# Pass 2: storage and ordering of the blur-update step buffer shared by the Vector engine and Pool

A Trainium2 kernel in raw Bass, reviewed for correctness before it was run.

## The reference

~~~python
import numpy as np
import jax
import jax.numpy as jnp
def _softmax(x, axis=-1):
    return jax.nn.softmax(x, axis=axis)
def _gelu(x):
    return jax.nn.gelu(x, approximate=True)
def _silu(x):
    return jax.nn.silu(x)
def _sigmoid(x):
    return jax.nn.sigmoid(x)
def _layernorm(x, axis=-1, eps=1e-5):
    m = jnp.mean(x, axis=axis, keepdims=True)
    v = jnp.var(x, axis=axis, keepdims=True)
    return (x - m) / jnp.sqrt(v + eps)
def _scatter_add(tgt, idx, src, axis=0):
    return tgt.at[idx].add(src)
def _segment_sum(src, seg, n):
    return jax.ops.segment_sum(src, seg, n)
kernel_name = 'mk_conv_preact_d4_conv_nchw8_8ea6ff'
def setup_inputs(seed: int = 0):
    np.random.seed(seed)
    _w = jnp.asarray
    def _rec_inputs():
        import jax
        import jax.numpy as jnp
        _gk = jax.random.key(seed)
        x = -0.0003929 + 0.9999 * jax.random.normal(jax.random.fold_in(_gk, 1), (8192, 8, 16, 16), jnp.float32)
        return x
    x = _rec_inputs()
    def _L0_conv_setup():
        import jax, jax.numpy as jnp
        import numpy as np
        def tt_matvec(cores, x):
            sin = [c.shape[2] for c in cores]
            sout = [c.shape[1] for c in cores]
            d = len(cores)
            batch_shape = x.shape[:-d]
            b = int(np.prod(batch_shape)) if batch_shape else 1
            M_rest = int(np.prod(sin[1:])) if d > 1 else 1
            z = x.reshape(b, 1, sin[0], M_rest, 1)
            Np = 1
            for k, c in enumerate(cores):
                z = jnp.einsum('bpmqr,rnms->bpnqs', z, c)
                Np *= sout[k]
                q = z.shape[3]
                s = z.shape[4]
                if k + 1 < d:
                    m_next = sin[k + 1]
                    z = z.reshape(b, Np, m_next, q // m_next, s)
            return z.reshape(batch_shape + tuple(sout))
        key = jax.random.key(seed)
        k = jax.random.split(key, 5)
        size_in = [8, 16, 16]
        size_out = [8, 16, 16]
        rank = [1, 8, 8, 1]
        B = 8192
        var = 2.0 / float(np.prod(size_in))
        scale = np.float32(var ** (1.0 / (2 * len(size_in))))
        x = jax.random.normal(k[0], (B, 8, 16, 16), dtype=jnp.float32)
        core0 = jax.random.normal(k[1], (rank[0], size_out[0], size_in[0], rank[1]), dtype=jnp.float32) * scale
        core1 = jax.random.normal(k[2], (rank[1], size_out[1], size_in[1], rank[2]), dtype=jnp.float32) * scale
        core2 = jax.random.normal(k[3], (rank[2], size_out[2], size_in[2], rank[3]), dtype=jnp.float32) * scale
        bias = jax.random.normal(k[4], tuple(size_out), dtype=jnp.float32) * 0.01
        return {'x': x, 'core0': core0, 'core1': core1, 'core2': core2, 'bias': bias}
    _L0_conv_all = _L0_conv_setup()
    _L0_conv_in = {k: v for k, v in _L0_conv_all.items() if k in ('core0', 'core1', 'core2', 'bias', )}
    del _L0_conv_all
    def _L1_conv_setup():
        import jax, jax.numpy as jnp
        from jax import lax
        import numpy as np
        B, C_IN, C_OUT, K, PAD, H, W = (16, 8, 8, 3, 1, 512, 512)
        EPS = 1e-05
        key = jax.random.key(seed)
        k1, k2, k3 = jax.random.split(key, 3)
        x = jax.random.normal(k1, (B, C_IN, H, W), dtype=jnp.float32)
        lin_w = jax.random.normal(k2, (C_IN, C_OUT, K * K), dtype=jnp.float32) * 0.05
        lin_b = jax.random.normal(k3, (C_IN, C_OUT), dtype=jnp.float32) * 0.05
        gamma = jnp.ones((C_OUT,), dtype=jnp.float32)
        beta = jnp.zeros((C_OUT,), dtype=jnp.float32)
        return {'x': x, 'lin_w': lin_w, 'lin_b': lin_b, 'gamma': gamma, 'beta': beta}
    _L1_conv_all = _L1_conv_setup()
    _L1_conv_in = {k: v for k, v in _L1_conv_all.items() if k in ('lin_w', 'lin_b', 'gamma', 'beta', )}
    del _L1_conv_all
    def _L2_conv_setup():
        import jax, jax.numpy as jnp
        import numpy as np
        K = 7
        SIGMA = 1.5
        THRESHOLD = 0.5
        NUM_ITERS = 2
        PAD = K // 2
        def _gaussian_kernel():
            coords = jnp.arange(K, dtype=jnp.float32) - (K - 1) / 2.0
            g = jnp.exp(-(coords[:, None] ** 2 + coords[None, :] ** 2) / (2.0 * SIGMA ** 2))
            return g / g.sum()
        key = jax.random.key(seed)
        x = jax.random.uniform(key, (8, 8, 512, 512), dtype=jnp.float32)
        return {'x': x}
    _L2_conv_all = _L2_conv_setup()
    _L2_conv_in = {k: v for k, v in _L2_conv_all.items() if k in ()}
    del _L2_conv_all
    def _L3_conv_setup():
        import jax, jax.numpy as jnp
        from jax import lax
        import numpy as np
        B, C_IN, C_OUT, K, PAD, H, W = (16, 8, 8, 3, 1, 512, 512)
        EPS = 1e-05
        key = jax.random.key(seed)
        k1, k2, k3 = jax.random.split(key, 3)
        x = jax.random.normal(k1, (B, C_IN, H, W), dtype=jnp.float32)
        lin_w = jax.random.normal(k2, (C_IN, C_OUT, K * K), dtype=jnp.float32) * 0.05
        lin_b = jax.random.normal(k3, (C_IN, C_OUT), dtype=jnp.float32) * 0.05
        gamma = jnp.ones((C_OUT,), dtype=jnp.float32)
        beta = jnp.zeros((C_OUT,), dtype=jnp.float32)
        return {'x': x, 'lin_w': lin_w, 'lin_b': lin_b, 'gamma': gamma, 'beta': beta}
    _L3_conv_all = _L3_conv_setup()
    _L3_conv_in = {k: v for k, v in _L3_conv_all.items() if k in ('lin_w', 'lin_b', 'gamma', 'beta', )}
    del _L3_conv_all
    return {
        "x": x,
        "L0_conv_core0": _L0_conv_in["core0"],
        "L0_conv_core1": _L0_conv_in["core1"],
        "L0_conv_core2": _L0_conv_in["core2"],
        "L0_conv_bias": _L0_conv_in["bias"],
        "L1_conv_lin_w": _L1_conv_in["lin_w"],
        "L1_conv_lin_b": _L1_conv_in["lin_b"],
        "L1_conv_gamma": _L1_conv_in["gamma"],
        "L1_conv_beta": _L1_conv_in["beta"],
        "L3_conv_lin_w": _L3_conv_in["lin_w"],
        "L3_conv_lin_b": _L3_conv_in["lin_b"],
        "L3_conv_gamma": _L3_conv_in["gamma"],
        "L3_conv_beta": _L3_conv_in["beta"],
    }
def reference(x, L0_conv_core0, L0_conv_core1, L0_conv_core2, L0_conv_bias, L1_conv_lin_w, L1_conv_lin_b, L1_conv_gamma, L1_conv_beta, L3_conv_lin_w, L3_conv_lin_b, L3_conv_gamma, L3_conv_beta):
    import jax
    import jax.numpy as jnp
    def _L0_conv_ref(x, core0, core1, core2, bias):
        import jax, jax.numpy as jnp
        import numpy as np
        def tt_matvec(cores, x):
            sin = [c.shape[2] for c in cores]
            sout = [c.shape[1] for c in cores]
            d = len(cores)
            batch_shape = x.shape[:-d]
            b = int(np.prod(batch_shape)) if batch_shape else 1
            M_rest = int(np.prod(sin[1:])) if d > 1 else 1
            z = x.reshape(b, 1, sin[0], M_rest, 1)
            Np = 1
            for k, c in enumerate(cores):
                z = jnp.einsum('bpmqr,rnms->bpnqs', z, c)
                Np *= sout[k]
                q = z.shape[3]
                s = z.shape[4]
                if k + 1 < d:
                    m_next = sin[k + 1]
                    z = z.reshape(b, Np, m_next, q // m_next, s)
            return z.reshape(batch_shape + tuple(sout))
        return tt_matvec([core0, core1, core2], x) + bias
    def _L1_conv_ref(x, lin_w, lin_b, gamma, beta):
        import jax, jax.numpy as jnp
        from jax import lax
        import numpy as np
        B, C_IN, C_OUT, K, PAD, H, W = (16, 8, 8, 3, 1, 512, 512)
        EPS = 1e-05
        c_in, c_out, kk = lin_w.shape
        k = int(round(kk ** 0.5))
        kernel = jnp.transpose(lin_w, (1, 0, 2)).reshape(c_out, c_in, k, k)
        bias = lin_b.sum(axis=0)
        y = lax.conv_general_dilated(x, kernel, window_strides=(1, 1), padding=[(PAD, PAD), (PAD, PAD)], dimension_numbers=('NCHW', 'OIHW', 'NCHW'))
        y = y + bias[None, :, None, None]
        mean = y.mean(axis=(0, 2, 3), keepdims=True)
        var = y.var(axis=(0, 2, 3), keepdims=True)
        y_hat = (y - mean) * lax.rsqrt(var + EPS)
        out = gamma[None, :, None, None] * y_hat + beta[None, :, None, None]
        return jax.nn.relu(out)
    def _L2_conv_ref(x):
        import jax, jax.numpy as jnp
        import numpy as np
        K = 7
        SIGMA = 1.5
        THRESHOLD = 0.5
        NUM_ITERS = 2
        PAD = K // 2
        def _gaussian_kernel():
            coords = jnp.arange(K, dtype=jnp.float32) - (K - 1) / 2.0
            g = jnp.exp(-(coords[:, None] ** 2 + coords[None, :] ** 2) / (2.0 * SIGMA ** 2))
            return g / g.sum()
        B, C, H, W = x.shape
        g = _gaussian_kernel().astype(x.dtype)
        kern = jnp.broadcast_to(g[None, None], (C, 1, K, K))
        def blur(m):
            return jax.lax.conv_general_dilated(m, kern, window_strides=(1, 1), padding=[(PAD, PAD), (PAD, PAD)], dimension_numbers=('NCHW', 'OIHW', 'NCHW'), feature_group_count=C)
        mask = jnp.clip(x, 0.0, 1.0)
        for _ in range(NUM_ITERS):
            filtered = blur(mask)
            local_mean_sq = blur(mask * mask)
            local_var = jnp.maximum(local_mean_sq - filtered * filtered, 0.0)
            edge_weight = jnp.exp(-local_var * 10.0)
            mask = edge_weight * filtered + (1.0 - edge_weight) * mask
        return (mask > THRESHOLD).astype(x.dtype)
    def _L3_conv_ref(x, lin_w, lin_b, gamma, beta):
        import jax, jax.numpy as jnp
        from jax import lax
        import numpy as np
        B, C_IN, C_OUT, K, PAD, H, W = (16, 8, 8, 3, 1, 512, 512)
        EPS = 1e-05
        c_in, c_out, kk = lin_w.shape
        k = int(round(kk ** 0.5))
        kernel = jnp.transpose(lin_w, (1, 0, 2)).reshape(c_out, c_in, k, k)
        bias = lin_b.sum(axis=0)
        y = lax.conv_general_dilated(x, kernel, window_strides=(1, 1), padding=[(PAD, PAD), (PAD, PAD)], dimension_numbers=('NCHW', 'OIHW', 'NCHW'))
        y = y + bias[None, :, None, None]
        mean = y.mean(axis=(0, 2, 3), keepdims=True)
        var = y.var(axis=(0, 2, 3), keepdims=True)
        y_hat = (y - mean) * lax.rsqrt(var + EPS)
        out = gamma[None, :, None, None] * y_hat + beta[None, :, None, None]
        return jax.nn.relu(out)
    def _gn(v, G=4, eps=1e-5):
        B_, C_, H_, W_ = v.shape
        g = v.reshape(B_, G, C_ // G, H_, W_)
        m = jnp.mean(g, axis=(2, 3, 4), keepdims=True)
        s = jnp.var(g, axis=(2, 3, 4), keepdims=True)
        return ((g - m) / jnp.sqrt(s + eps)).reshape(v.shape)
    def _ln_c(v, eps=1e-6):
        m = jnp.mean(v, axis=1, keepdims=True)
        s = jnp.var(v, axis=1, keepdims=True)
        return (v - m) / jnp.sqrt(s + eps)
    def _ln_t(v, eps=1e-5):
        m = jnp.mean(v, axis=-1, keepdims=True)
        s = jnp.var(v, axis=-1, keepdims=True)
        return (v - m) / jnp.sqrt(s + eps)
    def _to_tokens(v):
        B_, C_, H_, W_ = v.shape
        return v.reshape(B_, C_, H_ * W_).transpose(0, 2, 1)
    def _from_tokens(t, like):
        B_, C_, H_, W_ = like.shape
        return t.transpose(0, 2, 1).reshape(B_, C_, H_, W_)
    x = x + _L0_conv_ref(_gn(x), L0_conv_core0, L0_conv_core1, L0_conv_core2, L0_conv_bias)
    x = x + _L1_conv_ref(_gn(x), L1_conv_lin_w, L1_conv_lin_b, L1_conv_gamma, L1_conv_beta)
    x = x + _L2_conv_ref(_gn(x))
    x = x + _L3_conv_ref(_gn(x), L3_conv_lin_w, L3_conv_lin_b, L3_conv_gamma, L3_conv_beta)
    return x
_drawn_inputs = setup_inputs
def setup_inputs(seed=0):
    import zlib
    import numpy as np
    out = dict(_drawn_inputs(seed))
    spreads = {'L1_conv_gamma': (1.0, 0.6),
     'L1_conv_beta': (0.0, 0.8),
     'L3_conv_gamma': (1.0, 0.6),
     'L3_conv_beta': (0.0, 0.8)}
    factors = {'L0_conv_bias': 61.324, 'L1_conv_lin_b': 64.0, 'L3_conv_lin_b': 64.0}
    for name, (base, spread) in spreads.items():
        noise = np.random.default_rng([zlib.crc32(name.encode()), seed]).standard_normal(out[name].shape)
        drawn = base * np.exp(spread * noise) if base else spread * noise
        out[name] = jnp.asarray(drawn.astype(out[name].dtype))
    for name, factor in factors.items():
        out[name] = (out[name] * factor).astype(out[name].dtype)
    return out
~~~

## The kernel before

This version failed with a data race:

~~~text
RaceCondition: Single-core race (core 0)
WRITE(p2_step) without proper synchronization with prior op READ(p2_step) which is Pool instruction #743, but this WRITE is only synchronized with Pool instructions through #742.
Prior Instruction I-4965 :  PL TensorTensor wait:S[p2_step]>=5 out=[dt.float32@p2_mask_set:[[4096, 128], [1, 512]]] in=[dt.float32@p2_mask_set:[[4096, 128], [1, 512]], dt.float32@p2_step_set:[[2048, 128], [1, 512]]] op=AluOpType.add  update:S[p2_mask]++1
Current Instruction I-10986 : DVE TensorScalarPtr wait:S[p2_fsq]>=9 out=[dt.float32@p2_step_set:[[2048, 128], [1, 512]]] in=[dt.float32@p2_f0_set:[[512, 128], [1, 512]], 0.00390625, dt.float32@p2_mask_set+2048:[[4096, 128], [1, 512]]] op0=AluOpType.mult reverse0=False op1=AluOpType.subtract reverse1=False apply_transpose=False is_tensor_scalar_addr=False is_scalar_tensor_tensor=True is_tensor_tensor_scan=False negate_second_output=False  update:S[p2_diff]++1
~~~

Parts that the change does not touch are left out, as marked.

~~~python
import concourse.bass as bass
from concourse import mybir
from contextlib import ExitStack
F32 = mybir.dt.float32
F16 = mybir.dt.float16
ALU = mybir.AluOpType
ACT = mybir.ActivationFunctionType
P = 128
C, H, W = 8, 16, 16
HW = H * W
FEAT = C * HW
CH = C * H
GROUPS = 4
GF = FEAT // GROUPS
BLOCKS = FEAT // P
BANK = 512
RANK = 8
GN_EPS = 1e-5
BN_EPS = 1e-5
TT_SCALE = 64.0
CONV_SCALE = 64.0
BLUR_SCALE = 256.0
STAT = 6
TAPS = 9
class Tile:
# ... lines 26 to 33 left out
    def place(self, ring):
        return self.base % ring
def need(engine, semaphore, value):
    if not isinstance(value, int) or value > 0:
        engine.wait_ge(semaphore, value)
# ... lines 39 to 51 left out
def conv_steps(n):
    for w_in in range(max(0, 4 * n - 1), min(W, 4 * n + 5)):
        j0 = max(0, 4 * n - (w_in - 1))
        j1 = min(3, 4 * n + 4 - (w_in - 1))
        yield w_in, j0, j1
def blocks_of(ap):
    return ap.rearrange("b (k w) -> b k w", w=W)
def build_tt_matrix(nc, core0, core1, core2, diag8, w_hi, w_lo):
    half = H // 2
    k = RANK * half
    with ExitStack() as ctx:
        c0 = ctx.enter_context(nc.sbuf_tensor("tt_c0", [RANK, C, C], F32))
        c1 = ctx.enter_context(nc.sbuf_tensor("tt_c1", [RANK, H, H, RANK], F32))
        c2 = ctx.enter_context(nc.sbuf_tensor("tt_c2", [k, W, W], F32))
        dg = ctx.enter_context(nc.sbuf_tensor("tt_diag", [k, half], F32))
        a = ctx.enter_context(nc.sbuf_tensor("tt_a", [k, 2, C, C, H], F32))
        d = ctx.enter_context(nc.sbuf_tensor("tt_d", [k, W, half, W], F32))
        ps = [ctx.enter_context(nc.psum_tensor(f"tt_ps{i}", [P, BANK], F32)) for i in range(8)]
        cores_in = ctx.enter_context(nc.semaphore("tt_cores_in"))
        diag_in = ctx.enter_context(nc.semaphore("tt_diag_in"))
        a_banks = ctx.enter_context(nc.semaphore("tt_a_banks"))
        a_done = ctx.enter_context(nc.semaphore("tt_a_done"))
        d_done = ctx.enter_context(nc.semaphore("tt_d_done"))
        w_bank = ctx.enter_context(nc.semaphore("tt_w_bank"))
        hi_done = ctx.enter_context(nc.semaphore("tt_hi_done"))
        lo_done = ctx.enter_context(nc.semaphore("tt_lo_done"))
# ... lines 78 to 115 left out
        def _(dve):
            dve.wait_ge(diag_in, 16 * (half + 1))
            dve.tensor_tensor(d[:], c2[:].unsqueeze(2).broadcast_to([k, W, half, W]),
                              dg[:].unsqueeze(1).unsqueeze(3).broadcast_to([k, W, half, W]), ALU.mult).then_inc(d_done, 1)
            for mh in range(2):
                for g in range(2):
# ... lines 122 to 124 left out
            for i, (n2, mh, q) in enumerate(steps):
                dve.wait_ge(hi_done, i + 1)
                dve.scalar_tensor_tensor(place(w_lo, n2, mh, q), ps[i % 8][:].rearrange("p (m n) -> p m n", m=4),
                                         TT_SCALE, place(w_hi, n2, mh, q), ALU.mult, ALU.subtract).then_inc(lo_done, 1)
def build_conv_matrix(nc, layer, lin_w, shift, c_hi, c_lo):
    with (
        nc.sbuf_tensor(f"{layer}_cv_w", [CH, C, 3, 3], F32) as w,
        nc.sbuf_tensor(f"{layer}_cv_shift", [CH, 3, H], F32) as sh,
        nc.sbuf_tensor(f"{layer}_cv_sum", [CH, 3, C, H], F32) as total,
        nc.sbuf_tensor(f"{layer}_cv_part", [CH, 3, C, H], F32) as part,
        nc.semaphore(f"{layer}_cv_in") as cv_in,
        nc.semaphore(f"{layer}_cv_step") as cv_step,
        nc.Block() as block,
    ):
# ... lines 139 to 145 left out
        def _(dve):
            done = 0
            def tap(out, kh, j):
                return dve.tensor_tensor(out[:, j], w[:, :, kh, 2 - j].unsqueeze(2).broadcast_to([CH, C, H]),
                                         sh[:, kh].unsqueeze(1).broadcast_to([CH, C, H]), ALU.mult)
            dve.wait_ge(cv_in, 16 * (C + 1))
            for kh in range(3):
# ... lines 153 to 155 left out
                if kh:
                    dve.wait_ge(cv_step, done)
                    dve.tensor_tensor(total[:], total[:], part[:], ALU.add).then_inc(cv_step, 1)
                    done += 1
                    dve.wait_ge(cv_step, done)
            flat = total[:].rearrange("p j c h -> p (j c h)")
            dve.tensor_scalar(c_hi, flat, CONV_SCALE, None, ALU.mult).then_inc(cv_step, 1)
            done += 1
            dve.wait_ge(cv_step, done)
            dve.scalar_tensor_tensor(c_lo, flat, CONV_SCALE, c_hi, ALU.mult, ALU.subtract).then_inc(cv_step, 1)
def build_blur_matrix(nc, blur, b_hi, b_lo, ident, ident16):
    with (
        nc.sbuf_tensor("bl_f", [P, 2 * HW], F32) as f,
        nc.semaphore("bl_in") as bl_in,
        nc.semaphore("bl_hi") as bl_hi,
        nc.semaphore("bl_lo") as bl_lo,
        nc.Block() as block,
    ):
# ... lines 174 to 177 left out
        def _(dve):
            dve.wait_ge(bl_in, 16)
            dve.tensor_scalar(b_hi, f[:], BLUR_SCALE, None, ALU.mult).then_inc(bl_hi, 1)
            dve.wait_ge(bl_hi, 1)
            dve.scalar_tensor_tensor(b_lo, f[:], BLUR_SCALE, b_hi, ALU.mult, ALU.subtract).then_inc(bl_lo, 1)
            dve.tensor_copy(ident16, ident).then_inc(bl_lo, 1)
def batch_norm_factors(nc, layer, tiles, stats, lin_b, gamma, beta, factor, offset):
    with ExitStack() as ctx:
        all_stats = ctx.enter_context(nc.sbuf_tensor(f"{layer}_bn_all", [P, tiles, C, STAT], F32))
        mv = ctx.enter_context(nc.sbuf_tensor(f"{layer}_bn_mv", [P, C, 2], F32))
        ones = ctx.enter_context(nc.sbuf_tensor(f"{layer}_bn_ones", [P, P], F32))
        mean = ctx.enter_context(nc.sbuf_tensor(f"{layer}_bn_mean", [P, C], F32))
        dev = ctx.enter_context(nc.sbuf_tensor(f"{layer}_bn_dev", [P, C], F32))
        bias = ctx.enter_context(nc.sbuf_tensor(f"{layer}_bn_bias", [P, C], F32))
        lb = ctx.enter_context(nc.sbuf_tensor(f"{layer}_bn_lin_b", [P, C, C], F32))
        gm = ctx.enter_context(nc.sbuf_tensor(f"{layer}_bn_gamma", [P, C], F32))
        bt = ctx.enter_context(nc.sbuf_tensor(f"{layer}_bn_beta", [P, C], F32))
        root = ctx.enter_context(nc.sbuf_tensor(f"{layer}_bn_root", [P, C], F32))
        power = ctx.enter_context(nc.sbuf_tensor(f"{layer}_bn_power", [P, C], F32))
        ps = ctx.enter_context(nc.psum_tensor(f"{layer}_bn_ps", [P, 2, BANK], F32))
        bn_in = ctx.enter_context(nc.semaphore(f"{layer}_bn_in"))
        ones_done = ctx.enter_context(nc.semaphore(f"{layer}_bn_ones_done"))
        means = ctx.enter_context(nc.semaphore(f"{layer}_bn_means"))
        mean_sum = ctx.enter_context(nc.semaphore(f"{layer}_bn_mean_sum"))
        spread = ctx.enter_context(nc.semaphore(f"{layer}_bn_spread"))
        var_sum = ctx.enter_context(nc.semaphore(f"{layer}_bn_var_sum"))
        var_ready = ctx.enter_context(nc.semaphore(f"{layer}_bn_var"))
        root_done = ctx.enter_context(nc.semaphore(f"{layer}_bn_root_done"))
        step = ctx.enter_context(nc.semaphore(f"{layer}_bn_step"))
# ... lines 207 to 228 left out
        def _(dve):
            done = 0
            def then_wait(instruction):
                nonlocal done
                instruction.then_inc(step, 1)
                done += 1
                dve.wait_ge(step, done)
            dve.wait_ge(bn_in, 64)
            for c in range(C):
                last = dve.bn_aggr(mv[:, c, :], all_stats[:, :, c, :])
            then_wait(last)
            dve.tensor_copy(mean[:], mv[:, :, 0]).then_inc(means, 1)
            then_wait(dve.tensor_reduce(bias[:], lb[:].rearrange("p i o -> p o i"), mybir.AxisListType.X, ALU.add))
            dve.wait_ge(mean_sum, 1)
            then_wait(dve.tensor_copy(mean[:], ps[:, 0, 0:C]))
            then_wait(dve.tensor_tensor(dev[:], mv[:, :, 0], mean[:], ALU.subtract))
            then_wait(dve.tensor_tensor(dev[:], dev[:], dev[:], ALU.mult))
            dve.tensor_tensor(dev[:], dev[:], mv[:, :, 1], ALU.add).then_inc(spread, 1)
            dve.wait_ge(var_sum, 1)
            dve.tensor_scalar(dev[:], ps[:, 1, 0:C], BN_EPS, None, ALU.add).then_inc(var_ready, 1)
            dve.wait_ge(root_done, 2)
            then_wait(dve.tensor_tensor(factor, gm[:], root[:], ALU.mult))
            then_wait(dve.tensor_tensor(mean[:], mean[:], bias[:], ALU.add))
            then_wait(dve.tensor_tensor(bias[:], bias[:], mean[:], ALU.subtract))
            then_wait(dve.tensor_tensor(bias[:], bias[:], factor, ALU.mult))
            then_wait(dve.tensor_tensor(offset, bias[:], bt[:], ALU.add))
def pass_1(nc, tiles, x, tt_bias, w_hi, w_lo, c_hi, c_lo, ident, x1_out_d, y1_out_d, stats_d):
    with ExitStack() as ctx:
        def sb(name, shape, dt=F32):
            return ctx.enter_context(nc.sbuf_tensor(name, shape, dt))
        def sem(name):
            return ctx.enter_context(nc.semaphore(name))
# ... lines 261 to 281 left out
        tt_ps = [ctx.enter_context(nc.psum_tensor(f"p1_tt{i}", [P, BANK], F32)) for i in range(2)]
        cv_ps = [ctx.enter_context(nc.psum_tensor(f"p1_cv{i}", [P, BANK], F32)) for i in range(2)]
        tr_ps = [ctx.enter_context(nc.psum_tensor(f"p1_tr{i}", [P, BANK], F32)) for i in range(4)]
# ... lines 285 to 334 left out
        def _(pool):
# ... lines 336 to 339 left out
            def root_x(t):
                pool.wait_ge(x_moments, t.times(1, 1))
                pool.tensor_tensor(x_var[:], x_mv[:, :, 1], eps[:], ALU.add).then_inc(x_vared, 1)
                pool.wait_ge(x_vared, t.times(1, 1))
                pool.tensor_tensor(x_rstd[:], x_var[:], power[:], ALU.pow).then_inc(x_rooted, 1)
            def root_x1(t, g):
                pool.wait_ge(x1_moments, t.times(4, g + 1))
                pool.tensor_tensor(x1_var[:, g:g + 1], x1_mv[:, g, 1:2], eps[:, g:g + 1], ALU.add).then_inc(x1_vared, 1)
                pool.wait_ge(x1_vared, t.times(4, g + 1))
                pool.tensor_tensor(x1_rstd[:, g:g + 1], x1_var[:, g:g + 1], power[:, g:g + 1], ALU.pow).then_inc(x1_rooted, 1)
            def slot(t):
# ... lines 351 to 356 left out
                if nxt:
                    pool.wait_ge(xhat_done, t.times(1, 2))
                    pool.tensor_tensor(xs[:, (t + 1).place(2)], xs[:, (t + 1).place(2)], bias[:], ALU.add).then_inc(x_biased, 1)
                if cur:
                    root_x1(t, 3)
# ... lines 362 to 365 left out
        def _(pe):
            def transposes(out, source, free_sem, free, done):
                for j in range(4):
                    need(pe, free_sem, free(j))
                    for k in range(4 * j, 4 * j + 4):
                        last = nc.tensor.transpose(out[j][:, P * (k % 4):P * (k % 4) + P], source(k), ident)
                    last.then_inc(done, 1)
            def tt(t, n):
                need(pe, x1_done, t.times(4, n - 1))
                for k in range(BLOCKS):
                    if n == 0 and k % 4 == 0:
# ... lines 377 to 381 left out
            def slot(t):
# ... lines 383 to 390 left out
                if cur:
# ... lines 392 to 394 left out
                    for n in range(4):
                        need(pe, y1_done, t.times(4, n - 1))
                        steps = list(conv_steps(n))
                        for i, (w_in, j0, j1) in enumerate(steps):
# ... lines 399 to 408 left out
        def _(act):
            def slot(t):
# ... lines 411 to 416 left out
                if cur:
                    for j in range(4):
                        act.wait_ge(tr1, t.times(4, j + 1))
                        act.activation(x1T_hi[:, 4 * j:4 * j + 4, :], tr_ps[j][:].rearrange("p (k b) -> p k b", k=4),
                                       ACT.Copy).then_inc(tr1_hi, 1)
                    need(act, y1_stored, t.times(16))
                    need(act, y1_stats, t.times(1))
                    for n in range(4):
                        act.wait_ge(conv_done, t.times(4, n + 1))
# ... lines 426 to 429 left out
        def _(dve):
# ... lines 431 to 438 left out
            def norm_x(t):
                dve.wait_ge(x_rooted, t.times(1, 1))
                need(dve, tr0, t.times(4))
                for g in range(GROUPS):
                    last = dve.tensor_scalar(group(xhat[:], g), group(xs[:, t.place(2)], g), x_mv[:, g, 0:1],
                                             x_rstd[:, g:g + 1], ALU.subtract, ALU.mult)
                last.then_inc(xhat_done, 1)
            def residual(t, g):
                if g == 0:
                    dve.wait_ge(x_biased, t.times(1, 1))
                    need(dve, x1_stored, t.times(16))
                dve.wait_ge(tt_done, t.times(4, g + 1))
                dve.scalar_tensor_tensor(group(x1[:], g), tt_ps[g % 2][:], 1.0 / TT_SCALE, group(xs[:, t.place(2)], g),
                                         ALU.mult, ALU.add).then_inc(x1_done, 1)
                dve.wait_ge(x1_done, t.times(4, g + 1))
                dve.bn_stats(x1_st[:, g, :], group(x1[:], g))
                dve.drain()
                dve.bn_aggr(x1_mv[:, g, :], x1_st[:, g, :]).then_inc(x1_moments, 1)
            def norm_x1(t, g):
                dve.wait_ge(x1_rooted, t.times(4, g + 1))
                if g == 0:
                    need(dve, tr1, t.times(4))
                dve.tensor_scalar(group(x1hat[:], g), group(x1[:], g), x1_mv[:, g, 0:1], x1_rstd[:, g:g + 1],
                                  ALU.subtract, ALU.mult).then_inc(x1hat_done, 1)
            def low(t, j, lo, hi, hi_done, lo_done):
                dve.wait_ge(hi_done, t.times(4, j + 1))
                dve.tensor_tensor(lo[:, 4 * j:4 * j + 4, :], tr_ps[j][:].rearrange("p (k b) -> p k b", k=4),
                                  hi[:, 4 * j:4 * j + 4, :], ALU.subtract).then_inc(lo_done, 1)
            def slot(t):
                cur, nxt = exists(t, tiles), exists(t + 1, tiles)
# ... lines 469 to 491 left out
                if cur:
                    dve.wait_ge(y1_done, t.times(4, 4))
                    need(dve, st_stored, t.times(16))
                    for c in range(C):
                        last = dve.bn_stats(y_st[:, c, :], y1[:, :, H * c:H * c + H])
                    last.then_inc(y1_stats, 1)
            slots(dve, slot, -1, 1, tiles - 3, tiles - 1)
def pass_2(nc, tiles, x1_d, y1_d, factor, offset, b_hi, b_lo, c_hi, c_lo, ident, ident16, x3_d, y3_d, stats_d):
    CG = C // 2
    UNIT = CG * P
    with ExitStack() as ctx:
        def sb(name, shape, dt=F32):
            return ctx.enter_context(nc.sbuf_tensor(name, shape, dt))
        def sem(name):
            return ctx.enter_context(nc.semaphore(name))
        def pair(name):
            return [sem(f"{name}0"), sem(f"{name}1")]
        xs = sb("p2_x", [P, 4, FEAT])
        ys = sb("p2_y", [P, 2, W, CH])
        relu = sb("p2_relu", [P, FEAT])
        xhat = sb("p2_xhat", [P, FEAT])
        x3 = sb("p2_x3", [P, FEAT])
        x3hat = sb("p2_x3hat", [P, FEAT])
        mask = sb("p2_mask", [P, 2, 2, C, P])
        m_hi, m_lo = sb("p2_m_hi", [P, 2, 2, C, P], F16), sb("p2_m_lo", [P, 2, 2, C, P], F16)
        q_hi, q_lo = sb("p2_q_hi", [P, 2, 2, C, P], F16), sb("p2_q_lo", [P, 2, 2, C, P], F16)
        sq = sb("p2_sq", [P, 2, C, P])
        fsq = sb("p2_fsq", [P, 4, UNIT])
        var = sb("p2_var", [P, 4, UNIT])
        weight = sb("p2_weight", [P, 4, UNIT])
        step = sb("p2_step", [P, 4, UNIT])
        over = sb("p2_over", [P, 2, C, P], F16)
        x3T_hi, x3T_lo = sb("p2_x3T_hi", [P, W, P], F16), sb("p2_x3T_lo", [P, W, P], F16)
        y3 = sb("p2_y3", [P, W, CH])
        y_st = sb("p2_y_st", [P, C, STAT])
        st = [sb(f"p2_st{i}", [P, GROUPS, STAT]) for i in range(2)]
        mv = [sb(f"p2_mv{i}", [P, GROUPS, 2]) for i in range(2)]
        ve = [sb(f"p2_ve{i}", [P, GROUPS]) for i in range(2)]
        rstd = [sb(f"p2_rstd{i}", [P, GROUPS]) for i in range(2)]
        nmean = [sb(f"p2_nmean{i}", [P, GROUPS]) for i in range(2)]
        shift = [sb(f"p2_shift{i}", [P, GROUPS]) for i in range(2)]
        power = sb("p2_power", [P, GROUPS])
        eps = sb("p2_eps", [P, GROUPS])
        minus = sb("p2_minus", [P, GROUPS])
        def banks(name, dt=F32):
            return [ctx.enter_context(nc.psum_tensor(f"p2_{name}{i}", [P, 2048 // (4 if dt == F32 else 2)], dt)) for i in range(2)]
        f_ps, q_ps = banks("f"), banks("q")
        ps = banks("a") + banks("b")
        ps = ps[2:] + ps[:2]
        rows_ps = [bank[:].bitcast(F16) for bank in ps[2:]]
        x_in = [sem(f"p2_x_in{i}") for i in range(4)]
        y_in = pair("p2_y_in")
        power_set = sem("p2_power_set")
        relu_done = sem("p2_relu_done")
        x2_done = sem("p2_x2_done")
        moments, negated, vared = pair("p2_moments"), pair("p2_negated"), pair("p2_vared")
        powered, rooted = pair("p2_powered"), pair("p2_rooted")
        xhat_done = sem("p2_xhat_done")
        tr_mask = sem("p2_tr_mask")
        mask_in = sem("p2_mask_in")
        m_hi_done, sq_done, q_hi_done = pair("p2_m_hi"), pair("p2_sq"), pair("p2_q_hi")
        m_lo_done, q_lo_done = pair("p2_m_lo"), pair("p2_q_lo")
        f_done, q_done = sem("p2_f"), sem("p2_q")
        fsq_done, var_done, diff_done = sem("p2_fsq"), sem("p2_var"), sem("p2_diff")
        weight_done, step_done, mask_done = sem("p2_weight"), sem("p2_step"), sem("p2_mask")
        over_done = sem("p2_over")
        tr_over = sem("p2_tr_over")
# ... lines 559 to 574 left out
        def _(sp):
            sp.dma_start(xs[:, 0], x1_d[0]).then_inc(x_in[0], 16)
            sp.dma_start(ys[:, 0].rearrange("p w k -> p (w k)"), y1_d[0]).then_inc(y_in[0], 16)
            def slot(t):
                f = t + 3
                if exists(f, tiles):
                    need(sp, relu_done, t.times(1, 2))
                    sp.dma_start(ys[:, f.place(2)].rearrange("p w k -> p (w k)"), y1_d[f.times(1)]).then_inc(y_in[f.place(2)], 16)
                if exists(t - 1, tiles):
# ... lines 584 to 587 left out
                    sp.dma_start(x3_d[t.times(1, -1)], x3[:]).then_inc(x3_stored, 16)
                if exists(t - 2, tiles):
                    sp.wait_ge(y3_done, t.times(4, -4))
                    sp.dma_start(y3_d[t.times(1, -2)], y3[:].rearrange("p w k -> p (w k)")).then_inc(y3_stored, 16)
                    sp.wait_ge(y3_stats, t.times(1, -1))
                    sp.dma_start(stats_d[t.times(1, -2)], y_st[:].rearrange("p c s -> p (c s)")).then_inc(st_stored, 16)
            slots(sp, slot, -2, 3, tiles - 4, tiles + 1)
            sp.wait_ge(x3_stored, 16 * tiles)
            sp.wait_ge(y3_stored, 16 * tiles)
            sp.wait_ge(st_stored, 16 * tiles)
        @block.gpsimd
        def _(pool):
            pool.memset(power[:], -0.5).then_inc(power_set, 1)
            pool.memset(eps[:], GN_EPS).then_inc(power_set, 1)
            pool.memset(minus[:], -1.0).then_inc(power_set, 1)
            pool.wait_ge(power_set, 3)
            def root(t, i):
                pool.wait_ge(moments[i], t.times(1, 1))
                pool.tensor_tensor(ve[i][:], mv[i][:, :, 1], eps[:], ALU.add).then_inc(vared[i], 1)
                pool.tensor_tensor(nmean[i][:], mv[i][:, :, 0], minus[:], ALU.mult).then_inc(negated[i], 1)
                pool.wait_ge(vared[i], t.times(1, 1))
                pool.tensor_tensor(rstd[i][:], ve[i][:], power[:], ALU.pow).then_inc(powered[i], 1)
                pool.wait_ge(negated[i], t.times(1, 1))
                pool.wait_ge(powered[i], t.times(1, 1))
                pool.tensor_tensor(shift[i][:], nmean[i][:], rstd[i][:], ALU.mult).then_inc(rooted[i], 1)
            def update(t, it, cg):
                for o in range(2):
                    u = 4 * it + 2 * cg + o
                    m = flat(part(mask, t.place(2), cg, o))
                    pool.wait_ge(step_done, t.times(8, u + 1))
                    pool.tensor_tensor(m, m, step[:, u % 4, :], ALU.add).then_inc(mask_done, 1)
            def lows(t, it, cg):
                pool.wait_ge(m_hi_done[it], t.times(2, cg + 1))
                pool.tensor_tensor(part(m_lo, it, cg), part(mask, t.place(2), cg), part(m_hi, it, cg), ALU.subtract).then_inc(m_lo_done[it], 1)
                pool.wait_ge(q_hi_done[it], t.times(2, cg + 1))
                pool.tensor_tensor(part(q_lo, it, cg), sq[:, :, CG * cg:CG * cg + CG, :], part(q_hi, it, cg), ALU.subtract).then_inc(q_lo_done[it], 1)
            def slot(t):
                cur, nxt, prv, far = (exists(t + k, tiles) for k in (0, 1, -1, 2))
                f = t + 2
                if cur:
                    update(t, 0, 0)
                    lows(t, 1, 0)
                    update(t, 0, 1)
                if prv:
                    root(t - 1, 1)
                if cur:
                    lows(t, 1, 1)
                if nxt:
                    lows(t + 1, 0, 0)
                if far:
                    pool.wait_ge(relu_done, f.times(1, 1))
                    pool.wait_ge(x_in[f.place(4)], loaded(f, 4))
                    pool.tensor_tensor(xs[:, f.place(4)], xs[:, f.place(4)], relu[:], ALU.add).then_inc(x2_done, 1)
                if cur:
                    update(t, 1, 0)
                    update(t, 1, 1)
                if nxt:
                    lows(t + 1, 0, 1)
                if far:
                    root(f, 0)
            slots(pool, slot, -2, 3, tiles - 4, tiles + 1)
        @block.tensor
        def _(pe):
            def unit(t, it, cg, o):
                u = 4 * it + 2 * cg + o
                blocks = [(h, v) for v in range(3) for h in range(2)]
                need(pe, fsq_done, t.times(8, u - 1))
                need(pe, diff_done, t.times(8, u - 1))
                for bank, hi, lo, hi_done, lo_done, done in ((f_ps, m_hi, m_lo, m_hi_done, m_lo_done, f_done),
                                                           (q_ps, q_hi, q_lo, q_hi_done, q_lo_done, q_done)):
                    if done is q_done:
                        need(pe, var_done, t.times(8, u - 1))
                    pe.wait_ge(hi_done[it], t.times(2, cg + 1))
                    for h, v in blocks:
# ... lines 662 to 667 left out
            def slot(t):
# ... lines 669 to 683 left out
                if nxt:
                    pe.wait_ge(xhat_done, t.times(1, 2))
                    for j in range(4):
# ... lines 687 to 690 left out
                        else:
                            need(pe, mask_in, t.times(4, j + 1))
                        cg, half = j // 2, j % 2
                        for k in range(CG):
# ... lines 695 to 731 left out
        def _(act):
            def fsquare(t, it, cg, o):
                u = 4 * it + 2 * cg + o
                act.wait_ge(f_done, t.times(8, u + 1))
                need(act, var_done, t.times(8, u - 3))
                act.activation(fsq[:, u % 4, :], f_ps[o][:], ACT.Square, scale=1.0 / BLUR_SCALE).then_inc(fsq_done, 1)
            def weigh(t, it, cg, o):
                u = 4 * it + 2 * cg + o
                act.wait_ge(var_done, t.times(8, u + 1))
                need(act, step_done, t.times(8, u - 3))
                act.activation(weight[:, u % 4, :], var[:, u % 4, :], ACT.Exp, scale=-10.0).then_inc(weight_done, 1)
            def highs(t, it, cg):
                if it:
                    act.wait_ge(mask_done, t.times(8, 2 * cg + 2))
                    need(act, q_done, t.times(8, 2 * cg - 2))
                else:
                    act.wait_ge(mask_in, t.times(4, 2 * cg + 2))
                    need(act, q_done, t.times(8, 2 * cg - 6))
                act.activation(part(m_hi, it, cg), part(mask, t.place(2), cg), ACT.Copy).then_inc(m_hi_done[it], 1)
                need(act, q_lo_done[1 - it], t.times(2, cg + 1 if it else cg - 1))
                act.activation(sq[:, :, CG * cg:CG * cg + CG, :], part(mask, t.place(2), cg), ACT.Square).then_inc(sq_done[it], 1)
                act.wait_ge(sq_done[it], t.times(2, cg + 1))
# ... lines 754 to 760 left out
            def slot(t):
# ... lines 762 to 768 left out
                if nxt:
                    need(act, tr_mask, t.times(4, 4))
                    normalise(t + 1, 0, xhat[:], xs[:, (t + 1).place(4)], xhat_done)
                if cur:
# ... lines 773 to 781 left out
                if old:
                    need(act, y3_stored, t.times(16, -32))
                    need(act, y3_stats, t.times(1, -2))
                    for n in range(4):
                        act.wait_ge(conv_done, t.times(4, n - 7))
                        act.activation(y3[:, 4 * n:4 * n + 4, :], ps[n][:].rearrange("p (k b) -> p k b", k=4),
                                       ACT.Copy, scale=1.0 / CONV_SCALE).then_inc(y3_done, 1)
                if prv:
                    need(act, tr_x3, t.times(4, -4))
                    normalise(t - 1, 1, x3hat[:], x3[:], x3hat_done)
                if cur:
                    fsquare(t, 1, 0, 0)
                    fsquare(t, 1, 0, 1)
                if far:
                    act.wait_ge(y_in[f.place(2)], loaded(f, 2))
                    need(act, x2_done, f.times(1))
                    for c in range(C):
                        last = act.activation(relu[:, HW * c:HW * c + HW].rearrange("b (h w) -> b h w", w=W),
                                              ys[:, f.place(2), :, H * c:H * c + H].rearrange("b w h -> b h w"),
                                              ACT.Relu, bias=offset[:, c:c + 1], scale=factor[:, c:c + 1])
                    last.then_inc(relu_done, 1)
                if cur:
                    fsquare(t, 1, 1, 0)
                if prv:
                    for j in range(4):
                        act.wait_ge(tr_x3, t.times(4, j - 3))
                        act.activation(x3T_hi[:, 4 * j:4 * j + 4, :], ps[j][:].rearrange("p (k b) -> p k b", k=4),
                                       ACT.Copy).then_inc(x3_hi_done, 1)
                if cur:
                    fsquare(t, 1, 1, 1)
                    weigh(t, 1, 0, 0)
                    weigh(t, 1, 0, 1)
                    weigh(t, 1, 1, 0)
                    weigh(t, 1, 1, 1)
                if nxt:
                    highs(t + 1, 0, 1)
            slots(act, slot, -2, 3, tiles - 4, tiles + 1)
        @block.vector
        def _(dve):
            def norm_stats(t, i, source):
                for g in range(GROUPS):
                    dve.bn_stats(st[i][:, g, :], group(source, g))
                dve.drain()
                for g in range(GROUPS):
                    last = dve.bn_aggr(mv[i][:, g, :], st[i][:, g, :])
                last.then_inc(moments[i], 1)
            def differences(t, it, cg, o):
                u = 4 * it + 2 * cg + o
                m = flat(part(mask, t.place(2), cg, o))
                dve.wait_ge(fsq_done, t.times(8, u + 1))
                dve.scalar_tensor_tensor(step[:, u % 4, :], f_ps[o][:], 1.0 / BLUR_SCALE, m, ALU.mult, ALU.subtract).then_inc(diff_done, 1)
                dve.wait_ge(q_done, t.times(8, u + 1))
                need(dve, weight_done, t.times(8, u - 3))
                dve.scalar_tensor_tensor(var[:, u % 4, :], q_ps[o][:], 1.0 / BLUR_SCALE, fsq[:, u % 4, :], ALU.mult, ALU.subtract).then_inc(var_done, 1)
            def weighted(t, it, cg, o):
                u = 4 * it + 2 * cg + o
                dve.wait_ge(weight_done, t.times(8, u + 1))
                dve.wait_ge(diff_done, t.times(8, u + 1))
                dve.scalar_tensor_tensor(step[:, u % 4, :], weight[:, u % 4, :], 1.0, step[:, u % 4, :], ALU.min, ALU.mult).then_inc(step_done, 1)
            def threshold(t, cg):
                need(dve, tr_over, t.times(2, cg - 1))
                dve.wait_ge(mask_done, t.times(8, 4 + 2 * cg + 2))
                dve.tensor_scalar(over[:, :, CG * cg:CG * cg + CG, :], part(mask, t.place(2), cg), 0.5, None,
                                  ALU.is_gt).then_inc(over_done, 1)
            def slot(t):
                cur, nxt, prv, far, old = (exists(t + k, tiles) for k in (0, 1, -1, 2, -2))
                f = t + 2
                if cur:
                    differences(t, 0, 0, 0)
                if prv:
                    threshold(t - 1, 0)
                    threshold(t - 1, 1)
                if cur:
                    differences(t, 0, 0, 1)
                    weighted(t, 0, 0, 0)
                    weighted(t, 0, 0, 1)
                if prv:
                    need(dve, x3_stored, t.times(16, -16))
                    for j in range(2):
                        dve.wait_ge(tr_over, t.times(2, j - 1))
                        dve.tensor_tensor(x3[:, 1024 * j:1024 * j + 1024], rows_ps[j],
                                          xs[:, (t - 1).place(4), 1024 * j:1024 * j + 1024], ALU.add).then_inc(x3_done, 1)
                if cur:
                    differences(t, 0, 1, 0)
                    differences(t, 0, 1, 1)
                if nxt:
                    for j in range(4):
                        dve.wait_ge(tr_mask, t.times(4, j + 5))
                        dve.tensor_scalar(flat(part(mask, (t + 1).place(2), j // 2, j % 2)), ps[j][:], 0.0, 1.0,
                                          ALU.max, ALU.min).then_inc(mask_in, 1)
                if cur:
                    weighted(t, 0, 1, 0)
# ... lines 874 to 877 left out
                if old:
                    dve.wait_ge(y3_done, t.times(4, -4))
                    need(dve, st_stored, t.times(16, -32))
                    for c in range(C):
                        last = dve.bn_stats(y_st[:, c, :], y3[:, :, H * c:H * c + H])
# ... lines 883 to 887 left out
                if prv:
                    for j in range(4):
                        dve.wait_ge(x3_hi_done, t.times(4, j - 3))
                        dve.tensor_tensor(x3T_lo[:, 4 * j:4 * j + 4, :], ps[j][:].rearrange("p (k b) -> p k b", k=4),
                                          x3T_hi[:, 4 * j:4 * j + 4, :], ALU.subtract).then_inc(x3_lo_done, 1)
                if cur:
                    differences(t, 1, 1, 1)
# ... lines 895 to 902 left out
def pass_3(nc, tiles, x3_d, y3_d, factor, offset, out):
    with (
        nc.sbuf_tensor("p3_x", [P, 4, FEAT], F32) as xs,
        nc.sbuf_tensor("p3_y", [P, 4, W, CH], F32) as ys,
        nc.sbuf_tensor("p3_relu", [P, 4, FEAT], F32) as relu,
        ExitStack() as ctx,
    ):
        x_in = [ctx.enter_context(nc.semaphore(f"p3_x_in{i}")) for i in range(4)]
        y_in = [ctx.enter_context(nc.semaphore(f"p3_y_in{i}")) for i in range(4)]
        stored = [ctx.enter_context(nc.semaphore(f"p3_stored{i}")) for i in range(4)]
        relu_done = ctx.enter_context(nc.semaphore("p3_relu_done"))
        out_done = ctx.enter_context(nc.semaphore("p3_out_done"))
        block = ctx.enter_context(nc.Block())
        @block.sync
        def _(sp):
# ... lines 918 to 920 left out
            def slot(t):
                f = t + 2
                if exists(f, tiles):
                    need(sp, out_done, t.times(1, -1))
                    sp.dma_start(xs[:, f.place(4)], x3_d[f.times(1)]).then_inc(x_in[f.place(4)], 16)
                    sp.dma_start(ys[:, f.place(4)].rearrange("p w k -> p (w k)"), y3_d[f.times(1)]).then_inc(y_in[f.place(4)], 16)
# ... lines 927 to 944 left out
        def _(dve):
            def slot(t):
                dve.wait_ge(x_in[t.place(4)], loaded(t, 4))
                dve.wait_ge(relu_done, t.times(1, 1))
                dve.tensor_tensor(relu[:, t.place(4)], relu[:, t.place(4)], xs[:, t.place(4)], ALU.add).then_inc(out_done, 1)
            slots(dve, slot, 0, 4, tiles - 3, tiles - 1)
def program(nc, tiles, a, out):
    def dram(name, shape):
        return nc.dram_tensor(name, shape, F32).ap()
# ... lines 954 to 957 left out
    with ExitStack() as ctx:
        def sb(name, shape, dt=F32):
            return ctx.enter_context(nc.sbuf_tensor(name, shape, dt))
# ... lines 961 to 965 left out
        with (
            nc.sbuf_tensor("tt_hi", [P, BLOCKS, FEAT], F16) as w_hi,
            nc.sbuf_tensor("tt_lo", [P, BLOCKS, FEAT], F16) as w_lo,
# ... lines 969 to 982 left out
def load_identity(nc, identity, ident):
    with nc.semaphore("ident_in") as ident_in, nc.Block() as block:
# ... lines 985 to 1013 left out
_INS = ["x", "L0_conv_core0", "L0_conv_core1", "L0_conv_core2", "L0_conv_bias", "L1_conv_lin_w", "L1_conv_lin_b",
        "L1_conv_gamma", "L1_conv_beta", "L3_conv_lin_w", "L3_conv_lin_b", "L3_conv_gamma", "L3_conv_beta"]
def kernel(**inputs):
# ... lines 1017 to 1025 left out
    for name, a in given.items():
        arrays[f"in_{name}_dram"] = a
        aps[name] = nc.dram_tensor(f"in_{name}_dram", a.shape, _mybir.dt.from_np(a.dtype), kind="ExternalInput").ap()
    shape = given["x"].shape
    out = nc.dram_tensor("out_0_dram", shape, F32, kind="ExternalOutput").ap()
# ... lines 1031 to 1034 left out
~~~

## The change

Pass 2 runs two rounds of edge-weighted blur per batch tile, in eight units of 512 columns. The Vector engine forms `filtered - mask` in `step`, multiplies it by the edge weight in place, and Pool adds it to the mask. The change gives each of a tile's eight units its own slot in `step`, indexed by `u`. Before refilling a slot, the Vector engine waits on `mask_done` for the previous tile's Pool add of that unit, so the next tile's first difference can start early without stalling.

~~~diff
--- before.py
+++ after.py
@@ -518,9 +518,9 @@
         sq = sb("p2_sq", [P, 2, C, P])
         fsq = sb("p2_fsq", [P, 4, UNIT])
         var = sb("p2_var", [P, 4, UNIT])
         weight = sb("p2_weight", [P, 4, UNIT])
-        step = sb("p2_step", [P, 4, UNIT])
+        step = sb("p2_step", [P, 8, UNIT])
         over = sb("p2_over", [P, 2, C, P], F16)
         x3T_hi, x3T_lo = sb("p2_x3T_hi", [P, W, P], F16), sb("p2_x3T_lo", [P, W, P], F16)
         y3 = sb("p2_y3", [P, W, CH])
         y_st = sb("p2_y_st", [P, C, STAT])
@@ -614,9 +614,9 @@
                 for o in range(2):
                     u = 4 * it + 2 * cg + o
                     m = flat(part(mask, t.place(2), cg, o))
                     pool.wait_ge(step_done, t.times(8, u + 1))
-                    pool.tensor_tensor(m, m, step[:, u % 4, :], ALU.add).then_inc(mask_done, 1)
+                    pool.tensor_tensor(m, m, step[:, u, :], ALU.add).then_inc(mask_done, 1)
             def lows(t, it, cg):
                 pool.wait_ge(m_hi_done[it], t.times(2, cg + 1))
                 pool.tensor_tensor(part(m_lo, it, cg), part(mask, t.place(2), cg), part(m_hi, it, cg), ALU.subtract).then_inc(m_lo_done[it], 1)
                 pool.wait_ge(q_hi_done[it], t.times(2, cg + 1))
@@ -828,17 +828,18 @@
             def differences(t, it, cg, o):
                 u = 4 * it + 2 * cg + o
                 m = flat(part(mask, t.place(2), cg, o))
                 dve.wait_ge(fsq_done, t.times(8, u + 1))
-                dve.scalar_tensor_tensor(step[:, u % 4, :], f_ps[o][:], 1.0 / BLUR_SCALE, m, ALU.mult, ALU.subtract).then_inc(diff_done, 1)
+                need(dve, mask_done, t.times(8, u - 7))
+                dve.scalar_tensor_tensor(step[:, u, :], f_ps[o][:], 1.0 / BLUR_SCALE, m, ALU.mult, ALU.subtract).then_inc(diff_done, 1)
                 dve.wait_ge(q_done, t.times(8, u + 1))
                 need(dve, weight_done, t.times(8, u - 3))
                 dve.scalar_tensor_tensor(var[:, u % 4, :], q_ps[o][:], 1.0 / BLUR_SCALE, fsq[:, u % 4, :], ALU.mult, ALU.subtract).then_inc(var_done, 1)
             def weighted(t, it, cg, o):
                 u = 4 * it + 2 * cg + o
                 dve.wait_ge(weight_done, t.times(8, u + 1))
                 dve.wait_ge(diff_done, t.times(8, u + 1))
-                dve.scalar_tensor_tensor(step[:, u % 4, :], weight[:, u % 4, :], 1.0, step[:, u % 4, :], ALU.min, ALU.mult).then_inc(step_done, 1)
+                dve.scalar_tensor_tensor(step[:, u, :], weight[:, u % 4, :], 1.0, step[:, u, :], ALU.min, ALU.mult).then_inc(step_done, 1)
             def threshold(t, cg):
                 need(dve, tr_over, t.times(2, cg - 1))
                 dve.wait_ge(mask_done, t.times(8, 4 + 2 * cg + 2))
                 dve.tensor_scalar(over[:, :, CG * cg:CG * cg + CG, :], part(mask, t.place(2), cg), 0.5, None,
~~~

## The check

The check is the build for the chip, then a run in the instruction-level simulator with its race detector on. The run must end, and the outputs must be finite and agree with the reference within bounds. The ways it can end:

A. it passes
B. a data race: two accesses to the same memory (SBUF, PSUM or DRAM) that nothing orders, a PSUM bank conflict among them
C. a semaphore race: a wait that different increments can meet, or an increment or clear that is not ordered with a wait and can change what the wait sees
D. deadlock or hang: instructions wait on each other for ever, whether the build finds the cycle, the simulator stops, or the run times out
E. NaN or inf turns up in an output or on the way
F. wrong values: finite, but they differ from the reference by more than the check allows
G. a read of memory that was never written or still holds another tile's data, or an access out of bounds
H. the build refuses the kernel: no space, an operand or instruction that the hardware rules do not allow, or a check of the builder such as low-precision accumulation
I. the chip stops the program with an error

## The review, before the run

**The reported race.** Before the change, tile 1's unit 0 wrote slot 0 while tile 0's unit 4 might still be read by Pool (`wait:S[p2_step]>=5`). Units 1 to 7 come after `threshold(t - 1, …)`, which waits for `mask_done` at 8(t-1)+8. Only unit 0 runs ahead of that wait.

**`step` after the change.**
- The slot is `u`, so its previous reader is `update` for unit u of tile t-1.
- Pool runs updates in the order u = 0..7, and only they increment `mask_done`. Unit u of tile t-1 brings it to 8(t-1)+u+1 = 8t+u-7.
- The new line `need(dve, mask_done, t.times(8, u - 7))` waits for exactly that count.
- For t=0 the values are -7..0 and `need` skips them; every slot is fresh. For t=1, u=0 the wait is 1, which is the add of tile 0's unit 0.
- `weighted` waits for `diff_done` at 8t+u+1 before its in-place multiply. Pool waits for `step_done` at 8t+u+1.
- All four uses of `step` moved to `u`; none still says `u % 4`.

**Deadlock.** Unit 0 of tile t needs an add that Pool makes early in slot t-1. That add depends on `weighted(t-1,0,0,0)`, already past in Vector order. For u ≥ 1 the threshold wait already covers the count. No new cycle arises.

**The other rings, still four deep.**
- `fsq`: ACT waits for `var_done` at 8t+u-3, so the reader of unit u-4 is finished.
- `var`: DVE waits for `weight_done` at 8t+u-3. Safe.
- `weight`: ACT waits for `step_done` at 8t+u-3. Safe.
- `f_ps` and `q_ps`, two banks each: PE waits for `fsq_done`, `diff_done` and `var_done` at 8t+u-1. ACT and DVE both read `f_ps[o]`, but DVE first waits for `fsq_done` at 8t+u+1, so the reads do not collide.

**`mask`, two tiles deep.** Round 1's difference reads what Pool wrote in round 0. The chain is `mask_done`, `highs`, `m_hi_done`, PE, `f_done`, `fsq_done`. The refill for t+1 follows the threshold of t-1 in Vector order, with a `tr_over` wait between them. The `m_hi`, `m_lo`, `q_hi`, `q_lo` and `sq` reuse waits (`q_done` at 8t+2cg-6 or 8t+2cg-2, and `q_lo_done[1 - it]`) also come out right.

**Semaphores.** `mask_done` has one incrementing engine and reaches 512 at 64 tiles. No semaphore is added.

**Space.** `step` grows from 8 to 16 KiB per partition. `xs` 32, `ys` 16, `relu`/`xhat`/`x3`/`x3hat` 32, `mask` 16, the four fp16 parts 32, `sq`/`fsq`/`var`/`weight` 32, `step` 16, `over` 4, `x3T` 8 and `y3` 8 give 196 KiB, plus under 1 KiB of small tensors. The surrounding matrices and identities come to about 4 KiB by their shapes, so the total is near 201 KiB. The Trainium skill's page on SBUF gives about 208 KiB usable on trn2. Pass 1, with 128 KiB of `w_hi`/`w_lo`, appears at least as full and already built.

**Shapes and numerics.** `step[:, u, :]` is still [128, 512]. The arithmetic is unchanged; `ALU.min` with 1.0 on the weight stands in for clamping the variance at zero.

**Least trusted place.** The earlier run stopped at tile 1's first difference, so the later stages had hardly been exercised: thresholding, `x3`, its transposes, the second convolution and the reuse of `ps[0..3]`. The PE side of that bank sharing is mostly not shown. The visible consumers (`tr_over`, `x3_hi_done`, `y3_done`, `x3_stored`) carry counts that match their tiles. A leftover race there is the main risk.

A 82%, B 9%, C 1%, D 2%, E 0.5%, F 3%, G 0.5%, H 2%, I 0%.

Forecast: A

## The result

The version passed the check.

## Why

Two things changed together: `step` went from four slots to eight, and `differences` gained a wait on `mask_done`. The earlier run failed on this buffer and this version passed. No run shows either half alone.

**What the earlier race was.** Read `t.times(a, b)` as a·t + b, which the printed waits fit.
- The Pool add with `wait:S[p2_step]>=5` is tile 0, unit 4 (4 + 1). It reads `step` at offset 0, which is slot 4 % 4.
- The Vector write with `wait:S[p2_fsq]>=9` is tile 1, unit 0 (8 + 0 + 1). Its mask operand at `+2048` is the second tile's half. It writes slot 0 as well.
- In Vector code order, `differences(t, 0, 0, 0)` stands before `threshold(t - 1, 1)`, whose `mask_done` wait of 8(t-1)+8 covers every add of the earlier tile. Unit 0 alone ran ahead of it.

**Why eight slots remove it.** With `step[:, u, :]`, the previous reader of unit 0's slot is unit 0's add of the tile before, no longer unit 4's. The message says the write was already "synchronized with Pool instructions through #742". Unit 0's add precedes unit 4's add (#743) in Pool's code order, so it was already covered.

The code shows the same chain. Units 4 and 5 need `highs(t, 1, 0)`, which waits for `mask_done` at 8t+2. The Vector engine runs those units before the next tile's unit 0.

**The new wait.** `need(dve, mask_done, t.times(8, u - 7))` asks for 8(t-1)+u+1, exactly the count after the slot's last reader. It states an order that, by reading, the other waits already imply. It adds no new cycle, because waits that the Vector engine passes earlier in its code order already need the add it names.

A slip here could hang the kernel. With `u + 1` in place of `u - 7`, `differences(t, 0, 0, 0)` would wait for unit 0's own add. Pool makes that add only after `weighted(t, 0, 0, 0)`, which stands later in Vector order. Not run.

**The four accesses agree.** The write in `differences`, the input and output in `weighted`, and the read in `update` all use `u`. Had `update` kept `u % 4`, units 4 to 7 would have added the slots of units 0 to 3 to the mask. Had the shape stayed `[P, 4, UNIT]`, units 4 to 7 would have indexed past the tensor. Neither was run.

**In-place multiply and hand-over.** `weighted` waits for `diff_done` at 8t+u+1, although the writer is the same engine. Pool waits for `step_done` at 8t+u+1.

**The rings left at four.**
- `fsq` is refilled after `var_done` at 8t+u-3.
- `var` is refilled after `weight_done` at 8t+u-3.
- `weight` is refilled after `step_done` at 8t+u-3.

Each count names the single reader of unit u-4, so these buffers did not need to grow.

**Space.** `step` costs 8 KiB more per partition. The visible pass 2 tensors sum to about 196 KiB, plus small ones. The build accepted the total.

**What stays open.** Much of the PE code that shares `ps[0..3]` among transposes, blur rows and convolution is left out. That the sharing is ordered rests on the passing run. Whether the slots alone would have passed is a reading of the message and the code.

## On a chip

The mask is cut by `0.5` with `ALU.is_gt`, so a value near the threshold can flip between 0 and 1 on a small error in `ACT.Exp`. The Trainium skill's page on ScalarE activation LUTs reports measured exp errors of up to 165 ULP. How close the masks come to 0.5 on a chip, and how near the simulator's Exp is to the hardware's, is not shown.

## The review in hindsight

The forecast was right. The step that decided it was counting the slot's last reader: "Unit u of tile t-1 brings it to 8(t-1)+u+1 = 8t+u-7", matched against the new wait, together with the check that "none still says `u % 4`". Tracing the old race to unit 0 alone, through the place of `threshold` in Vector order, was also sound. It showed that, from one tile to the next, unit 0's early write was the one that no wait held back from the earlier tile's last adds.

One point stopped short. The review says "For u ≥ 1 the threshold wait already covers the count" and leaves unit 0 to the new wait. The tool message already placed the Vector write after all Pool work through #742, which includes unit 0's add of tile 0. So, by reading and not by a run, the larger buffer carries the repair, and the wait restates an order already there.

The place it trusted least, the sharing of `ps[0..3]`, held in the run. With most of the PE lines left out, giving that place the largest share of the remaining doubt was reasonable.

## What to carry to other kernels

When a ring buffer races, work out which earlier use owns the slot, and ask which waits already order that use before the new write. Adding slots moves the conflict to an older reader, and that alone may be enough when older readers are already covered. After such a change, check that every access uses the new index and that the wait's count equals the semaphore's value after the slot's last reader. Then check that the engine being held does not itself have to run later code to produce that count.
